# A change to a kernel

A Trainium2 kernel in Tile for eight cores. Each change is traced through the code before it is run; then its result is given, and at the end why.

## The inputs

From the reference program:

~~~python
kernel_name = 'mk_adj_resnorm_d2_adj_r2_5b0937'
~~~

The reference program's inputs, by name, type and shape, before any split over the cores:

~~~text
x: bfloat16 [16, 512, 128]
adj: bfloat16 [512, 512]
L0_gnn_W1: bfloat16 [256, 128]
L0_gnn_b1: bfloat16 [256]
L0_gnn_g1: bfloat16 [256]
L0_gnn_be1: bfloat16 [256]
L0_gnn_W2: bfloat16 [128, 256]
L0_gnn_b2: bfloat16 [128]
L0_gnn_g2: bfloat16 [128]
L0_gnn_be2: bfloat16 [128]
L1_gnn_alpha_train: bfloat16 [512]
L1_gnn_w: bfloat16 [128, 128]
L1_gnn_d: bfloat16 [128]
L1_gnn_fc_in_w: bfloat16 [128, 128]
L1_gnn_fc_in_b: bfloat16 [128]
~~~

## The kernel

This version passes the check below.

~~~python
import concourse.bass as bass
import concourse.tile as tile
from concourse import mybir
from concourse.kernels.custom_comms.operand import DstId, get_peer_info, remote_transfer
from concourse.libnrt import ArmIdentity
from math import comb
BF = mybir.dt.bfloat16
F32 = mybir.dt.float32
ALU = mybir.AluOpType
ACT = mybir.ActivationFunctionType
AX = mybir.AxisListType
EPS = 1e-5
DT = 0.125
SH = 0.125
GROUPS = [list(range(8))]
BY_LOGICAL = {ArmIdentity(k, n=128).logical: ArmIdentity(k, n=128).pa for k in range(128)}
def input_shard_spec():
    return {"x": (("core_a", "core_b", "hbm"), None, None)}
def kernel(tc, ins, outs):
    nc = tc.nc
    out = outs[0]
    V, S, P, T = nc.vector, nc.scalar, nc.gpsimd, nc.tensor
    with tc.sbuf_pool(name="c", bufs=1) as sb, tc.psum_pool(name="pm", bufs=8) as pm:
        def st(shape, dt, name):
            return sb.tile(shape, dt, name=name)
        def bank(nm, dt=F32):
            return pm.tile([128, 512 if dt == F32 else 1024], dt, name=nm, tag="bank")
        wn = st([128, 128], BF, "wn")
        vec = st([8, 128], BF, "vec")
        al = st([128, 4], BF, "al")
        A = st([128, 4, 512], BF, "A")
        X = st([128, 2, 512], BF, "X")
        w1n = st([128, 2, 128], BF, "w1n")
        w2n = st([128, 256], BF, "w2n")
        fcw = st([128, 128], BF, "fcw")
        ident = st([128, 128], BF, "ident")
        ident2 = st([128, 128], BF, "ident2")
        dI = st([128, 128], BF, "dI")
        ones = st([128, 128], BF, "ones")
        mones = st([128, 1], BF, "mones")
        Cb = st([128, 128], BF, "Cb")
        ex1 = st([128, 2, 3], F32, "ex1")
        ex2 = st([128, 3], F32, "ex2")
        ev1 = st([128, 8, 6], F32, "ev1")
        ev2 = st([128, 8, 3], F32, "ev2")
        GX2 = st([128, 8, 4, 64], BF, "GX2")
        GX3 = st([128, 8, 4, 64], BF, "GX3")
        G3 = st([128, 4, 512], BF, "G3")
        every = [st([128, 8, 512], BF, f"every{b}") for b in range(2)]
        pid = nc.tensor.partition_id()
        coefs = sorted({comb(k, j) for k in range(8) for j in range(k + 1)})
        sid = {c: st([128, 128], BF, f"sid{c}") for c in coefs + [9]}
        fcs = {c: st([128, 128], BF, f"fcs{c}") for c in sorted({comb(8, j) for j in range(9)})}
        with tc.collective(replica_groups=GROUPS, shared_outs=[ev1[:], ev2[:], GX2[:], GX3[:], every[0][:], every[1][:]], sems=10) as cc, \
                tc.manual_schedule():
            S.preload_act_table_set("natural_log_exp_and_others")
            adj = ins["adj"].rearrange("(p k) m -> p k m", k=4)
            nc.sync.dma_start(A[:, 0:2, :], adj[:, 0:2, :])
            nc.scalar.dma_start(A[:, 2:4, :], adj[:, 2:4, :])
            nc.sync.dma_start(X[:], ins["x"].rearrange("b (p k) d -> p b (k d)", k=4))
            nc.sync.dma_start(w1n[:], ins["L0_gnn_W1"].rearrange("(c p) d -> p c d", c=2))
            nc.sync.dma_start(al[:], ins["L1_gnn_alpha_train"].rearrange("(p k) -> p k", k=4))
            nc.sync.dma_start(wn[:], ins["L1_gnn_w"][:, :])
            nc.sync.dma_start(vec[4:5, :], ins["L1_gnn_d"][:].unsqueeze(0))
            nc.sync.dma_start(vec[0:2, :], ins["L0_gnn_g1"].rearrange("(c p) -> c p", c=2))
            nc.sync.dma_start(vec[2:4, :], ins["L0_gnn_be1"].rearrange("(c p) -> c p", c=2))
            nc.sync.dma_start(vec[5:6, :], ins["L1_gnn_fc_in_b"][:].unsqueeze(0))
            nc.sync.dma_start(vec[6:7, :], ins["L0_gnn_g2"][:].unsqueeze(0))
            nc.sync.dma_start(vec[7:8, :], ins["L0_gnn_be2"][:].unsqueeze(0))
            V.memset(ones[:], 1.0)
            V.memset(mones[:], -1.0)
            V.memset(ex1[:], 1.0)
            V.memset(ex2[:], 1.0)
            eps = st([128, 1], F32, "eps")
            V.memset(eps[:], EPS)
            shb = st([128, 1], F32, "shb")
            V.memset(shb[:], SH)
            P.affine_select(out=ident[:], in_=ones[:], compare_op=ALU.is_equal, fill=0.0, base=0,
                            pattern=[[-1, 128]], channel_multiplier=1)
            nc.gpsimd.dma_start(fcw[:], ins["L1_gnn_fc_in_w"][:, :])
            nc.gpsimd.dma_start(w2n[:], ins["L0_gnn_W2"][:, :])
            wide = ones[:].unsqueeze(1).to_broadcast([128, 4, 128])
            def warm(n, nm, half=False):
                wb = bank(nm)
                for _ in range(n):
                    T.matmul(wb[:], lhsT=ones[:], rhs=wide, start=True, stop=True)
                if half:
                    T.matmul(wb[:, 0:256], lhsT=ones[:], rhs=wide[:, 0:2, :], start=True, stop=True)
            warm(5, "w0", True)
            A4 = A[:].rearrange("p k (q j) -> p k j q", j=4)
            rs = st([128, 4], F32, "rs")
            junkA = st([128, 512], BF, "junkA")
            Ad = st([128, 4, 128], BF, "Ad")
            dps = bank("dps")
            ats = [bank(f"at{j}", BF) for j in range(4)]
            V.tensor_scalar(Cb[:], ident[:], 1.0 / 128, None, ALU.subtract)
            V.tensor_scalar(dI[:], ident[:], -1.0, None, ALU.mult)
            V.tensor_scalar(ident2[:], ident[:], 2.0, None, ALU.mult)
            sl = list(sid)
            for c in sl[:10]:
                V.tensor_scalar(sid[c][:], Cb[:], DT * c, None, ALU.mult)
            for k in range(4):
                P.affine_select(out=Ad[:, k, :], in_=A4[:, k, k, :], compare_op=ALU.is_equal, fill=0.0, base=0,
                                pattern=[[-1, 128]], channel_multiplier=1)
                if k % 2 == 0:
                    S.activation(junkA[:], A[:, k, :], ACT.Copy, accum_out=rs[:, k:k + 1])
                else:
                    V.tensor_reduce(rs[:, k:k + 1], A[:, k, :], AX.X, ALU.add)
            first = [True]
            def colsum(k):
                for j in range(4):
                    T.matmul(dps[:, j:j + 1], lhsT=A4[:, k, j, :], rhs=ones[:, 0:1], start=first[0], stop=False,
                             skip_group_check=True)
                    first[0] = False
            def tposeA(j, k):
                T.transpose(ats[j][:, k * 128:(k + 1) * 128], A4[:, k, j, :], ident[:])
            for k in range(2):
                colsum(k)
                for j in range(4):
                    tposeA(j, k)
            for k in range(2, 4):
                colsum(k)
            for j in range(4):
                T.matmul(dps[:, j:j + 1], lhsT=Ad[:, j, :], rhs=mones[:], start=False, stop=True, skip_group_check=True)
            for j in range(4):
                for k in range(2, 4):
                    tposeA(j, k)
            deg = st([128, 4], F32, "deg")
            dinv = st([128, 4], F32, "dinv")
            V.scalar_tensor_tensor(deg[:], dps[:, 0:4], 1.0, rs[:, 0:4], ALU.add, ALU.add)
            S.activation(deg[:], deg[:], ACT.Ln)
            S.activation(dinv[:], deg[:], ACT.Exp, scale=-0.5)
            AT = st([128, 4, 512], BF, "AT")
            for j in range(3):
                S.copy(AT[:, j, :], ats[j][:, 0:512])
            ab = st([128, 4], F32, "ab")
            S.activation(ab[:], al[:], ACT.Exp, scale=-1.0)
            Xs = st([128, 2, 4, 128], BF, "Xs")
            Xv = X[:].rearrange("p b (k d) -> p b k d", k=4)
            dR = st([128, 4, 128], BF, "dR")
            for k in range(4):
                V.tensor_scalar(Xs[:, 0, k, :], Xv[:, 0, k, :], dinv[:, k:k + 1], None, ALU.mult)
            for k in range(4):
                V.tensor_scalar(dR[:, k, :], ident[:], dinv[:, k:k + 1], None, ALU.mult)
            V.tensor_copy(AT[:, 3, :], ats[3][:, 0:512])
            V.tensor_scalar(ab[:], ab[:], 1.0, 2.0 / DT, ALU.add, ALU.mult)
            for k in range(2):
                P.tensor_scalar(Xs[:, 1, k, :], Xv[:, 1, k, :], dinv[:, k:k + 1], None, ALU.mult)
            V.tensor_scalar(Xs[:, 1, 2, :], Xv[:, 1, 2, :], dinv[:, 2:3], None, ALU.mult)
            V.reciprocal(ab[:], ab[:])
            V.tensor_scalar(Xs[:, 1, 3, :], Xv[:, 1, 3, :], dinv[:, 3:4], None, ALU.mult)
            G = st([128, 4, 512], BF, "G")
            G4 = G[:].rearrange("p k (q j) -> p k j q", j=4)
            for k in range(4):
                P.tensor_tensor(A4[:, k, k, :], A4[:, k, k, :], ident[:], ALU.subtract)
            P.tensor_scalar(G[:, 3, :], A[:, 3, :], ab[:, 3:4], None, ALU.mult)
            drow = st([128, 512], F32, "drow")
            aggT = st([128, 2, 512], BF, "aggT")
            wT = st([128, 128], BF, "wT")
            w1T = st([128, 256], BF, "w1T")
            tp = bank("tp", BF)
            T.transpose(tp[:, 256:384], w1n[:, 0, :], ident[:])
            T.transpose(tp[:, 384:512], w1n[:, 1, :], ident[:])
            T.transpose(tp[:, 0:128], wn[:], ident[:])
            agg = [bank("agg0")]
            def agg_id(b):
                for j in range(4):
                    T.matmul(agg[b][:, j * 128:(j + 1) * 128], lhsT=Xs[:, b, j, :], rhs=ident[:],
                             start=(j == 0), stop=False, skip_group_check=True)
            def agg_mm(b, j):
                T.matmul(agg[b][:], lhsT=Xs[:, b, j, :], rhs=AT[:, j, :], start=False, stop=(j == 3), skip_group_check=True)
            agg_id(0)
            for j in range(2):
                agg_mm(0, j)
            drp = bank("drp")
            T.matmul(drp[:], lhsT=ones[:], rhs=dR[:].rearrange("p k q -> p (k q)"), start=True, stop=True)
            for j in range(2, 4):
                agg_mm(0, j)
            S.copy(drow[:], drp[:])
            S.copy(w1T[:], tp[:, 256:512])
            for k in (0, 1):
                S.activation(G[:, k, :], A[:, k, :], ACT.Copy, scale=ab[:, k:k + 1])
            asum = st([128, 2], F32, "asum")
            ahl = st([128, 2], BF, "ahl")
            def scale_agg(b):
                V.tensor_tensor_reduce(aggT[:, b, :], agg[b][:], drow[:], 1.0, 0.0, ALU.mult, ALU.add, asum[:, b:b + 1])
            fm = st([128, 1], F32, "fm")
            fb = st([128, 1], F32, "fb")
            V.tensor_reduce(fm[:], fcw[:], AX.X, ALU.add)
            scale_agg(0)
            V.tensor_scalar(G[:, 2, :], A[:, 2, :], ab[:, 2:3], None, ALU.mult)
            agg.append(bank("agg1"))
            agg_id(1)
            for j in range(4):
                agg_mm(1, j)
            tv = bank("tv", BF)
            T.transpose(tv[:, 0:8], vec[:], ident[0:8, 0:8])
            T.transpose(tv[:, 512:640], w2n[:, 0:128], ident[:])
            T.transpose(tv[:, 640:768], w2n[:, 128:256], ident[:])
            h1 = {}
            bs = st([128, 2, 2, 6], F32, "bs")
            def do_w1(b):
                for c in range(2):
                    h1[c, b] = bank(f"h1{c}{b}")
                    T.matmul(h1[c, b][:], lhsT=w1T[:, c * 128:(c + 1) * 128], rhs=aggT[:, b, :], start=True, stop=True)
            do_w1(0)
            scale_agg(1)
            vc = st([128, 8], F32, "vc")
            V.tensor_copy(vc[:], tv[:, 0:8])
            ssq = st([128, 2], F32, "ssq")
            junk1 = st([128, 512], BF, "junk1")
            S.activation(junk1[:], h1[0, 0][:], ACT.Square, scale=1.0 / 32, accum_out=ssq[:, 0:1])
            V.tensor_tensor(asum[:, 0:1], asum[:, 0:1], asum[:, 1:2], ALU.add)
            V.bn_stats(bs[:, 1, 0, :], h1[1, 0][:])
            do_w1(1)
            V.tensor_copy(ahl[:, 0:1], asum[:, 0:1])
            V.tensor_tensor(ahl[:, 1:2], asum[:, 0:1], ahl[:, 0:1], ALU.subtract)
            smp = bank("smp")
            T.matmul(smp[:, 0:1], lhsT=w1T[:, 0:128], rhs=ahl[:, 0:1], start=True, stop=False)
            T.matmul(smp[:, 0:1], lhsT=w1T[:, 0:128], rhs=ahl[:, 1:2], start=False, stop=True)
            S.activation(junk1[:], h1[0, 1][:], ACT.Square, scale=1.0 / 32, accum_out=ssq[:, 1:2])
            xtp = bank("xtp", BF)
            for b in range(2):
                for k in range(4):
                    T.transpose(xtp[:, b * 512 + k * 128:b * 512 + (k + 1) * 128], Xv[:, b, k, :], ident[:])
            V.bn_stats(bs[:, 1, 1, :], h1[1, 1][:])
            m2 = st([128, 1], F32, "m2")
            V.tensor_scalar(ex1[:, 0, 1:2], smp[:, 0:1], 1.0 / 1024, None, ALU.mult)
            V.tensor_tensor(m2[:], ex1[:, 0, 1:2], ex1[:, 0, 1:2], ALU.mult)
            V.bn_aggr(ex1[:, 1, 1:3], bs[:, 1].rearrange("p b s -> p (b s)"))
            V.scalar_tensor_tensor(ex1[:, 0, 2:3], ssq[:, 0:1], ssq[:, 1:2], m2[:], ALU.add, ALU.subtract)
            inc1 = cc.remote_dma_broadcast_einops(ev1[:], ex1[:].rearrange("p c s -> p (c s)"),
                                                  remote_sem=cc.sems[0], repeat="R p f -> S p R f")
            cc.wait_inc(cc.sems[0], inc1, acquire=[ev1[:]])
            hs = st([128, 2, 2, 512], BF, "hs")
            for b in range(2):
                S.activation(hs[:, 0, b, :], h1[0, b][:], ACT.Copy, scale=vc[:, 0:1])
            V.tensor_scalar(hs[:, 1, 0, :], h1[1, 0][:], vc[:, 1:2], None, ALU.mult)
            S.activation(hs[:, 1, 1, :], h1[1, 1][:], ACT.Copy, scale=vc[:, 1:2])
            V.tensor_copy(wT[:], tp[:, 0:128])
            dc = st([128, 1], F32, "dc")
            V.tensor_scalar(dc[:], vc[:, 4:5], 0.0, 1.0, ALU.max, ALU.min)
            wTd = st([128, 128], BF, "wTd")
            V.tensor_scalar(wTd[:], wT[:], dc[:], None, ALU.mult)
            xT = st([128, 2, 512], BF, "xT")
            w2T = st([128, 256], BF, "w2T")
            S.copy(w2T[:], tv[:, 512:768])
            GT = st([128, 4, 512], BF, "GT")
            gs = st([128, 2, 4, 64], BF, "gs")
            gts = [bank(f"gt{h}", BF) for h in range(2)]
            for h in range(2):
                for jj in range(2):
                    for k in range(4):
                        o = jj * 512 + k * 128
                        T.transpose(gts[h][:, o:o + 128], G4[:, k, h * 2 + jj, :], ident[:])
            wp = bank("wp")
            T.matmul(wp[:, 0:128], lhsT=wT[:], rhs=wTd[:], start=True, stop=False)
            T.matmul(wp[:, 0:128], lhsT=ident[:], rhs=dI[:], start=False, stop=True)
            D = st([128, 128], BF, "D")
            S.copy(GT[:, 0:2, :].rearrange("p j n -> p (j n)"), gts[0][:])
            V.tensor_copy(GT[:, 2:4, :].rearrange("p j n -> p (j n)"), gts[1][:])
            warm(2, "w3")
            Pq = st([128, 10, 128], BF, "Pq")
            D2 = st([128, 128], BF, "D2")
            def Pk(k):
                return Pq[:, k if k < 4 else k + 1, :]
            P.tensor_copy(Pk(0), Cb[:])
            P.tensor_scalar(fb[:], vc[:, 5:6], 1.0 / SH, None, ALU.mult)
            P.tensor_tensor(fm[:], fb[:], fm[:], ALU.subtract)
            P.tensor_scalar(fm[:], fm[:], 1.0 / 128, None, ALU.mult)
            for c in fcs:
                P.tensor_scalar(fcs[c][:], fcw[:], fm[:], float(c), ALU.add, ALU.mult)
            for c in sl[10:]:
                P.tensor_scalar(sid[c][:], Cb[:], DT * c, None, ALU.mult)
            def gpow(i):
                gp = bank(f"gp{i}")
                for j in range(4):
                    for k in range(4):
                        rhs = GT[:, k, bass.ds(pid * 64, 64)] if i == 0 else gs[:, 0, k, :]
                        T.matmul(gp[:, j * 64:(j + 1) * 64], lhsT=G4[:, k, j, :], rhs=rhs, start=(k == 0), stop=(k == 3))
                return gp
            S.activation(D[:], wp[:, 0:128], ACT.Copy, scale=DT)
            gp0 = gpow(0)
            p1 = wp
            T.matmul(p1[:, 128:256], lhsT=ident[:], rhs=Cb[:], start=True, stop=False, skip_group_check=True)
            T.matmul(p1[:, 128:256], lhsT=D[:], rhs=Cb[:], start=False, stop=True, skip_group_check=True)
            T.matmul(p1[:, 256:384], lhsT=ident2[:], rhs=D[:], start=False, stop=False, skip_group_check=True)
            T.matmul(p1[:, 256:384], lhsT=D[:], rhs=D[:], start=False, stop=True, skip_group_check=True)
            mv1 = st([128, 2, 2], F32, "mv1")
            sd1 = st([128, 2], F32, "sd1")
            rs1 = st([128, 2], F32, "rs1")
            mg1 = st([128, 2], F32, "mg1")
            u1 = st([128, 2], F32, "u1")
            for c in range(2):
                V.bn_aggr(mv1[:, c, :], ev1[:, :, 3 * c:3 * c + 3])
            S.activation(rs1[:], mv1[:, :, 1], ACT.Ln, bias=eps[:])
            V.tensor_tensor(mg1[:], mv1[:, :, 0], vc[:, 0:2], ALU.mult)
            S.activation(sd1[:], rs1[:], ACT.Exp, scale=0.5)
            S.activation(rs1[:], rs1[:], ACT.Exp, scale=-0.5)
            for c in range(2):
                V.scalar_tensor_tensor(u1[:, c:c + 1], sd1[:, c:c + 1], vc[:, 2 + c:3 + c], mg1[:, c:c + 1], ALU.mult, ALU.subtract)
            hT = st([128, 2, 2, 512], BF, "hT")
            w2s = st([128, 256], BF, "w2s")
            o2 = {}
            bs2 = st([128, 2, 6], F32, "bs2")
            def relu(c, b):
                V.tensor_scalar(hT[:, c, b, :], hs[:, c, b, :], u1[:, c:c + 1], 0.0, ALU.add, ALU.max)
            def do_w2(b):
                o2[b] = bank(f"o2{b}")
                for c in (0, 1):
                    T.matmul(o2[b][:], lhsT=w2s[:, c * 128:(c + 1) * 128], rhs=hT[:, c, b, :], start=(c == 0), stop=(c == 1))
            for c in range(2):
                S.activation(w2s[:, c * 128:(c + 1) * 128], w2T[:, c * 128:(c + 1) * 128], ACT.Copy, scale=rs1[:, c:c + 1])
            relu(0, 0)
            relu(1, 0)
            relu(1, 1)
            relu(0, 1)
            do_w2(0)
            do_w2(1)
            S.copy(Pk(1), p1[:, 128:256])
            S.copy(D2[:], p1[:, 256:384])
            S.copy(gs[:, 0, :, :].rearrange("p j c -> p (j c)"), gp0[:, 0:256])
            S.activation(xT[:].rearrange("p b n -> p (b n)"), xtp[:], ACT.Identity, bias=vc[:, 7:8])
            p2 = bank("p2")
            T.matmul(p2[:, 0:256], lhsT=ident[:], rhs=Pq[:, 0:2, :], start=True, stop=False, skip_group_check=True)
            T.matmul(p2[:, 0:256], lhsT=D2[:], rhs=Pq[:, 0:2, :], start=False, stop=True, skip_group_check=True)
            T.matmul(p2[:, 256:384], lhsT=ident2[:], rhs=D2[:], start=False, stop=False, skip_group_check=True)
            T.matmul(p2[:, 256:384], lhsT=D2[:], rhs=D2[:], start=False, stop=True, skip_group_check=True)
            S.copy(Pq[:, 2:5, :].rearrange("p k e -> p (k e)"), p2[:, 0:384])
            gp1 = gpow(1)
            S.copy(gs[:, 1, :, :].rearrange("p j c -> p (j c)"), gp1[:, 0:256])
            p3 = bank("p3")
            p3o = p3[:].rearrange("p (k e) -> p k e", k=4)
            T.matmul(p3o, lhsT=ident[:], rhs=Pq[:, 0:4, :], start=True, stop=False)
            T.matmul(p3o, lhsT=Pq[:, 4, :], rhs=Pq[:, 0:4, :], start=False, stop=True)
            S.copy(Pq[:, 5:9, :].rearrange("p k e -> p (k e)"), p3[:])
            V.bn_stats(bs2[:, 0, :], o2[0][:])
            V.bn_stats(bs2[:, 1, :], o2[1][:])
            V.bn_aggr(ex2[:, 1:3], bs2[:].rearrange("p b s -> p (b s)"))
            inc2 = cc.remote_dma_broadcast_einops(ev2[:], ex2[:], remote_sem=cc.sems[1], repeat="R p f -> S p R f")
            cc.wait_inc(cc.sems[1], inc2, acquire=[ev2[:]])
            incg2 = cc.remote_dma_broadcast_einops(GX2[:].rearrange("p r j c -> p r (j c)"), gs[:, 0].rearrange("p j c -> p (j c)"),
                                                   remote_sem=cc.sems[2], repeat="R p f -> S p R f")
            cc.wait_inc(cc.sems[2], incg2, acquire=[GX2[:]])
            incg3 = cc.remote_dma_broadcast_einops(GX3[:].rearrange("p r j c -> p r (j c)"), gs[:, 1].rearrange("p j c -> p (j c)"),
                                                   remote_sem=cc.sems[3], repeat="R p f -> S p R f")
            cc.wait_inc(cc.sems[3], incg3, acquire=[GX3[:]])
            os2 = st([128, 2, 512], BF, "os2")
            for b in range(2):
                V.tensor_scalar(os2[:, b, :], o2[b][:], vc[:, 6:7], None, ALU.mult)
            z = {}
            for b in range(2):
                for h in range(2):
                    z[b, h] = bank(f"z{b}{h}")
            for b in range(2):
                for k in range(4):
                    T.matmul(z[b, k // 2][:, (k % 2) * 128:(k % 2 + 1) * 128], lhsT=xT[:, b, k * 128:(k + 1) * 128], rhs=Cb[:],
                             start=(k % 2 == 0), stop=False, skip_group_check=True)
            M = st([128, 9, 128], BF, "M")
            def do_M(i, jjs=range(3), mp=None):
                mp = mp or bank(f"mp{i}")
                for jj in jjs:
                    j = 3 * i + jj
                    o = mp[:, jj * 128:(jj + 1) * 128]
                    T.matmul(o, lhsT=fcs[comb(8, j)][:], rhs=Pk(8 - j), start=(jj == jjs[0] and len(jjs) > 1), stop=(j == 8), skip_group_check=True)
                    for q in range(0, 8 - j):
                        cq = comb(q + j, j)
                        if j == 0 and q == 0:
                            cq = 9
                        T.matmul(o, lhsT=sid[cq][:], rhs=Pk(q), start=False, stop=(q == 7 - j), skip_group_check=True)
                return mp
            def evac_M(i, mp):
                V.tensor_copy(M[:, 3 * i:3 * i + 3, :].rearrange("p j e -> p (j e)"), mp[:, 0:384])
            mp2 = do_M(2)
            p4 = bank("p4")
            T.matmul(p4[:, 0:128], lhsT=ident[:], rhs=Pk(4), start=True, stop=False)
            T.matmul(p4[:, 0:128], lhsT=Pq[:, 4, :], rhs=Pk(4), start=False, stop=True)
            mp1 = do_M(1)
            mv2 = st([128, 2], F32, "mv2")
            s2 = st([128, 1], F32, "s2")
            mg2 = st([128, 1], F32, "mg2")
            V.bn_aggr(mv2[:], ev2[:])
            V.tensor_tensor(mg2[:], mv2[:, 0:1], vc[:, 6:7], ALU.mult)
            S.activation(s2[:], mv2[:, 1:2], ACT.Ln, bias=eps[:])
            S.activation(s2[:], s2[:], ACT.Exp, scale=-0.5)
            S.copy(Pk(8), p4[:, 0:128])
            oT = st([128, 2, 512], BF, "oT")
            for b in range(2):
                V.tensor_scalar(oT[:, b, :], os2[:, b, :], mg2[:], s2[:], ALU.subtract, ALU.mult)
            S.copy(M[:, 6:9, :].rearrange("p j e -> p (j e)"), mp2[:, 0:384])
            def do_z(b):
                for k in range(4):
                    T.matmul(z[b, k // 2][:, (k % 2) * 128:(k % 2 + 1) * 128], lhsT=oT[:, b, k * 128:(k + 1) * 128], rhs=Cb[:],
                             start=False, stop=True, skip_group_check=True)
            def ln_stats(zd, za, ss, b6, ja):
                nd, na = len(zd), len(za)
                for g in range(max(nd, na)):
                    if g < nd:
                        V.bn_stats(b6[:, g, :], zd[g])
                    if g < na:
                        S.activation(ja[:], za[g], ACT.Square, scale=128 ** -0.5, accum_out=ss[:, nd + g, 1:2])
                for g in range(nd):
                    V.bn_aggr(ss[:, g, :], b6[:, g, :])
            def layernorm(zd, za, dst, shift, nm):
                nd, na = len(zd), len(za)
                ss = st([128, nd + na, 2], F32, f"ss{nm}")
                b6 = st([128, nd, 6], F32, f"b6{nm}")
                ja = st([128, 128], BF, f"ja{nm}")
                ln_stats(zd, za, ss, b6, ja)
                S.activation(ss[:, :, 1], ss[:, :, 1], ACT.Ln, bias=eps[:])
                S.activation(ss[:, :, 1], ss[:, :, 1], ACT.Exp, scale=-0.5)
                for g in range(max(nd, na)):
                    if g < nd:
                        V.tensor_scalar(dst(g), zd[g], ss[:, g, 1:2], shift, ALU.mult, ALU.add)
                    if g < na:
                        S.activation(dst(nd + g), za[g], ACT.Copy, bias=shift, scale=ss[:, nd + g, 1:2])
            def blk(t, i):
                return t[:, i * 128:(i + 1) * 128]
            y = st([128, 2, 4, 128], BF, "y")
            do_z(0)
            do_z(1)
            mp0 = do_M(0, (2, 1))
            for b in range(2):
                layernorm([blk(z[b, 0], 0), blk(z[b, 0], 1)], [blk(z[b, 1], 0), blk(z[b, 1], 1)],
                          lambda g: y[:, b, g, :], SH, f"a{b}")
            for j in range(4):
                P.tensor_copy(G3[:, j, :].rearrange("p (r c) -> p r c", r=8), GX3[:, :, j, :])
            U = st([128, 3, 2, 512], BF, "U")
            def do_u(i, b):
                up = bank(f"u{i}{b}")
                for j in range(4):
                    rhs = GT[:, j, :] if i == 1 else GX2[:, :, j, :]
                    T.matmul(up[:], lhsT=y[:, b, j, :], rhs=rhs, start=(j == 0), stop=(j == 3))
                if i == 1:
                    V.tensor_copy(U[:, i, b, :], up[:])
                else:
                    S.copy(U[:, i, b, :], up[:])
            def do_yT(b):
                yp = bank(f"yp{b}", BF)
                for k in range(4):
                    T.transpose(yp[:, k * 128:(k + 1) * 128], y[:, b, k, :], ident[:])
                V.tensor_copy(U[:, 0, b, :], yp[:, 0:512])
            Zp = {}
            Zs = {}
            def reg(stage, b, k):
                if (stage, b) == (0, 1):
                    return blk(Zp[stage, b, k], 0)
                return blk(Zp[stage, b, k // 2], k % 2)
            def do_m(stage, b, ks=range(4), ii=range(3)):
                own = (stage, b) == (0, 1)
                for k in ks:
                    if ii[0] == 0 and (own or k % 2 == 0):
                        Zp[stage, b, k if own else k // 2] = bank(f"Z{stage}{b}{k}")
                for i in ii:
                    for k in ks:
                        T.matmul(reg(stage, b, k), lhsT=U[:, i, b, k * 128:(k + 1) * 128], rhs=M[:, 3 * stage + i, :],
                                 start=((own or k % 2 == 0) and i == 0), stop=(stage == 2 and i == 2), skip_group_check=True)
            def do_app(stage, b, ks=range(4)):
                for k in ks:
                    for j in range(4):
                        T.matmul(reg(stage, b, k), lhsT=G3[:, j, k * 128:(k + 1) * 128], rhs=Zs[stage + 1, b][:, j, :], start=False, stop=(j == 3),
                                 skip_group_check=True)
            def evac(stage, b):
                zs = Zs[stage, b] = st([128, 4, 128], BF, f"Zs{stage}{b}")
                V.tensor_copy(zs[:, 0:2, :].rearrange("p k e -> p (k e)"), Zp[stage, b, 0][:, 0:256])
                S.copy(zs[:, 2:4, :].rearrange("p k e -> p (k e)"), Zp[stage, b, 1][:, 0:256])
            o_sb = [st([128, 4, 128], BF, f"o_sb{b}") for b in range(2)]
            ov = out.rearrange("(r b) (p k) d -> p r b (k d)", b=2, k=4)
            def gather(b, pieces):
                flat = o_sb[b][:].rearrange("p k d -> p (k d)")
                parts = [(1, 4), (4, 8)]
                for arm in tc.SwitchCoreId([mybir.EngineType.Pool, mybir.EngineType.SP], n=128):
                    r = arm.logical % 8
                    pa0 = BY_LOGICAL[arm.logical - r]
                    for lo, hi, *sems in pieces:
                        for (q0, q1), sem in zip(parts, sems):
                            if q0 <= r < q1:
                                cc.remote_dma_fused([remote_transfer(
                                    dst_ids=[DstId(rid=pa0.rid, pnc=pa0.pnc)], dma_engine_mask=get_peer_info(arm.pa, pa0).peer_dma_mask,
                                    remote_sem=cc.sems[sem].sem, src=flat[:, lo:hi], dst=every[b][:, r, lo:hi])])
                    if r == 0:
                        for lo, hi, *sems in pieces:
                            for (q0, q1), sem in zip(parts, sems):
                                total = sum(bin(get_peer_info(BY_LOGICAL[arm.logical + q], pa0).peer_dma_mask).count("1") for q in range(q0, q1))
                                cc.wait_inc(cc.sems[sem], total, acquire=[every[b][:, q0:q1, lo:hi]], expected_ns=1500)
                                nc.sync.dma_start(ov[:, q0:q1, b, lo:hi], every[b][:, q0:q1, lo:hi])
            do_u(1, 0)
            do_yT(0)
            do_M(0, (0,), mp0)
            do_u(2, 0)
            evac_M(1, mp1)
            do_u(1, 1)
            do_m(2, 0)
            evac(2, 0)
            do_yT(1)
            evac_M(0, mp0)
            do_m(1, 0)
            do_app(1, 0)
            evac(1, 0)
            do_m(0, 0)
            do_app(0, 0)
            ss0 = st([128, 4, 2], F32, "ss0")
            b60 = st([128, 2, 6], F32, "b60")
            ja0 = st([128, 128], BF, "ja0")
            ln_stats([reg(0, 0, 0), reg(0, 0, 1)], [reg(0, 0, 2), reg(0, 0, 3)], ss0, b60, ja0)
            S.activation(ss0[:, :, 1], ss0[:, :, 1], ACT.Ln, bias=eps[:])
            S.activation(ss0[:, :, 1], ss0[:, :, 1], ACT.Exp, scale=-0.5)
            do_u(2, 1)
            for k in range(2):
                V.tensor_scalar(o_sb[0][:, k, :], reg(0, 0, k), ss0[:, k, 1:2], None, ALU.mult)
                S.activation(o_sb[0][:, k + 2, :], reg(0, 0, k + 2), ACT.Copy, scale=ss0[:, k + 2, 1:2])
            nc.sync.dma_start(ov[:, 0, 0, :], o_sb[0][:].rearrange("p k d -> p (k d)"))
            gather(0, [(0, 512, 4, 5)])
            do_m(2, 1, ii=(0, 1))
            do_m(1, 1, ii=(0, 1))
            do_m(2, 1, ii=(2,))
            evac(2, 1)
            do_m(1, 1, ii=(2,))
            do_m(0, 1, ii=(0,))
            do_app(1, 1)
            evac(1, 1)
            do_m(0, 1, ii=(1, 2))
            do_app(0, 1)
            ssf = st([128, 4, 2], F32, "ssf")
            b6f = st([128, 4, 6], F32, "b6f")
            def f_std(h):
                sv = ssf[:, 2 * h:2 * h + 2, 1]
                S.activation(sv, sv, ACT.Ln, bias=eps[:])
                S.activation(sv, sv, ACT.Exp, scale=-0.5)
            def f_norm(k):
                if k % 2 == 0:
                    V.tensor_scalar(o_sb[1][:, k, :], reg(0, 1, k), ssf[:, k, 1:2], None, ALU.mult)
                else:
                    S.activation(o_sb[1][:, k, :], reg(0, 1, k), ACT.Copy, scale=ssf[:, k, 1:2])
            V.bn_stats(b6f[:, 0, :], reg(0, 1, 0))
            S.activation(ja0[:], reg(0, 1, 1), ACT.Square, scale=128 ** -0.5, accum_out=ssf[:, 1, 1:2])
            V.bn_aggr(ssf[:, 0, :], b6f[:, 0, :])
            f_std(0)
            for k in (2, 3):
                V.bn_stats(b6f[:, k, :], reg(0, 1, k))
            f_norm(0)
            f_norm(1)
            for k in (2, 3):
                V.bn_aggr(ssf[:, k, :], b6f[:, k, :])
            f_std(1)
            f_norm(2)
            f_norm(3)
            nc.sync.dma_start(ov[:, 0, 1, :], o_sb[1][:].rearrange("p k d -> p (k d)"))
            gather(1, [(0, 256, 6, 7), (256, 512, 8, 9)])
~~~

## The check

Each version is built for the chip and then run in the instruction-level simulator with its race detector on. The run must end, and the outputs must be finite and agree with the reference within bounds. A version can fail by a data race, a semaphore race, a deadlock, NaN or inf, wrong values, a read of memory that it has not written, or a refusal by the build. The simulator fills memory that was never written with NaN and refuses most reads of bytes that still belong to an earlier tile. Tile gives a tile its slot at its first write; tiles of one tag take their slots in the order in which the code first writes them, while other ready work may be reordered; a deadlock over slots is found when the kernel is built.

## Change 1, to the kernel above

~~~diff
--- before.py
+++ after.py
@@ -131,29 +131,32 @@
             S.activation(deg[:], deg[:], ACT.Ln)
             S.activation(dinv[:], deg[:], ACT.Exp, scale=-0.5)
             AT = st([128, 4, 512], BF, "AT")
-            for j in range(3):
-                S.copy(AT[:, j, :], ats[j][:, 0:512])
             ab = st([128, 4], F32, "ab")
-            S.activation(ab[:], al[:], ACT.Exp, scale=-1.0)
             Xs = st([128, 2, 4, 128], BF, "Xs")
             Xv = X[:].rearrange("p b (k d) -> p b k d", k=4)
             dR = st([128, 4, 128], BF, "dR")
-            for k in range(4):
-                V.tensor_scalar(Xs[:, 0, k, :], Xv[:, 0, k, :], dinv[:, k:k + 1], None, ALU.mult)
-            for k in range(4):
+            def xs(E, b, k):
+                E.tensor_scalar(Xs[:, b, k, :], Xv[:, b, k, :], dinv[:, k:k + 1], None, ALU.mult)
+            V.tensor_copy(AT[:, 0, :], ats[0][:, 0:512])
+            for k in range(2):
+                S.activation(dR[:, k, :], ident[:], ACT.Copy, scale=dinv[:, k:k + 1])
+            for k in range(2, 4):
                 V.tensor_scalar(dR[:, k, :], ident[:], dinv[:, k:k + 1], None, ALU.mult)
-            V.tensor_copy(AT[:, 3, :], ats[3][:, 0:512])
-            V.tensor_scalar(ab[:], ab[:], 1.0, 2.0 / DT, ALU.add, ALU.mult)
             for k in range(2):
-                P.tensor_scalar(Xs[:, 1, k, :], Xv[:, 1, k, :], dinv[:, k:k + 1], None, ALU.mult)
-            V.tensor_scalar(Xs[:, 1, 2, :], Xv[:, 1, 2, :], dinv[:, 2:3], None, ALU.mult)
-            V.reciprocal(ab[:], ab[:])
-            V.tensor_scalar(Xs[:, 1, 3, :], Xv[:, 1, 3, :], dinv[:, 3:4], None, ALU.mult)
+                xs(V, 0, k)
+            for k in range(2, 4):
+                xs(P, 0, k)
+            S.copy(AT[:, 1, :], ats[1][:, 0:512])
+            for j in range(2, 4):
+                V.tensor_copy(AT[:, j, :], ats[j][:, 0:512])
+            xs(P, 1, 0)
+            for k in range(1, 4):
+                xs(V, 1, k)
             G = st([128, 4, 512], BF, "G")
             G4 = G[:].rearrange("p k (q j) -> p k j q", j=4)
-            for k in range(4):
+            for k in (0, 2, 1, 3):
                 P.tensor_tensor(A4[:, k, k, :], A4[:, k, k, :], ident[:], ALU.subtract)
-            P.tensor_scalar(G[:, 3, :], A[:, 3, :], ab[:, 3:4], None, ALU.mult)
+            P.tensor_scalar(G[:, 1, :], A[:, 1, :], ab[:, 1:2], None, ALU.mult)
             drow = st([128, 512], F32, "drow")
             aggT = st([128, 2, 512], BF, "aggT")
             wT = st([128, 128], BF, "wT")
@@ -169,17 +172,17 @@
                              start=(j == 0), stop=False, skip_group_check=True)
             def agg_mm(b, j):
                 T.matmul(agg[b][:], lhsT=Xs[:, b, j, :], rhs=AT[:, j, :], start=False, stop=(j == 3), skip_group_check=True)
-            agg_id(0)
-            for j in range(2):
-                agg_mm(0, j)
             drp = bank("drp")
             T.matmul(drp[:], lhsT=ones[:], rhs=dR[:].rearrange("p k q -> p (k q)"), start=True, stop=True)
-            for j in range(2, 4):
+            agg_id(0)
+            for j in range(4):
                 agg_mm(0, j)
             S.copy(drow[:], drp[:])
+            S.activation(ab[:], al[:], ACT.Exp, scale=-1.0)
             S.copy(w1T[:], tp[:, 256:512])
-            for k in (0, 1):
-                S.activation(G[:, k, :], A[:, k, :], ACT.Copy, scale=ab[:, k:k + 1])
+            V.tensor_scalar(ab[:], ab[:], 1.0, 2.0 / DT, ALU.add, ALU.mult)
+            V.reciprocal(ab[:], ab[:])
+            S.activation(G[:, 0, :], A[:, 0, :], ACT.Copy, scale=ab[:, 0:1])
             asum = st([128, 2], F32, "asum")
             ahl = st([128, 2], BF, "ahl")
             def scale_agg(b):
@@ -193,10 +196,6 @@
             agg_id(1)
             for j in range(4):
                 agg_mm(1, j)
-            tv = bank("tv", BF)
-            T.transpose(tv[:, 0:8], vec[:], ident[0:8, 0:8])
-            T.transpose(tv[:, 512:640], w2n[:, 0:128], ident[:])
-            T.transpose(tv[:, 640:768], w2n[:, 128:256], ident[:])
             h1 = {}
             bs = st([128, 2, 2, 6], F32, "bs")
             def do_w1(b):
@@ -206,32 +205,37 @@
             do_w1(0)
             scale_agg(1)
             vc = st([128, 8], F32, "vc")
-            V.tensor_copy(vc[:], tv[:, 0:8])
             ssq = st([128, 2], F32, "ssq")
             junk1 = st([128, 512], BF, "junk1")
+            m2 = st([128, 1], F32, "m2")
             S.activation(junk1[:], h1[0, 0][:], ACT.Square, scale=1.0 / 32, accum_out=ssq[:, 0:1])
-            V.tensor_tensor(asum[:, 0:1], asum[:, 0:1], asum[:, 1:2], ALU.add)
+            do_w1(1)
             V.bn_stats(bs[:, 1, 0, :], h1[1, 0][:])
-            do_w1(1)
-            V.tensor_copy(ahl[:, 0:1], asum[:, 0:1])
-            V.tensor_tensor(ahl[:, 1:2], asum[:, 0:1], ahl[:, 0:1], ALU.subtract)
+            S.activation(asum[:, 0:1], asum[:, 0:1], ACT.Identity, bias=asum[:, 1:2])
+            S.copy(ahl[:, 0:1], asum[:, 0:1])
+            S.activation(ahl[:, 1:2], ahl[:, 0:1], ACT.Identity, bias=asum[:, 0:1], scale=-1.0)
             smp = bank("smp")
             T.matmul(smp[:, 0:1], lhsT=w1T[:, 0:128], rhs=ahl[:, 0:1], start=True, stop=False)
             T.matmul(smp[:, 0:1], lhsT=w1T[:, 0:128], rhs=ahl[:, 1:2], start=False, stop=True)
             S.activation(junk1[:], h1[0, 1][:], ACT.Square, scale=1.0 / 32, accum_out=ssq[:, 1:2])
+            S.activation(ex1[:, 0, 1:2], smp[:, 0:1], ACT.Copy, scale=1.0 / 1024)
+            S.activation(m2[:], smp[:, 0:1], ACT.Square, scale=1.0 / 1024)
+            tv = bank("tv", BF)
+            T.transpose(tv[:, 0:8], vec[:], ident[0:8, 0:8])
+            T.transpose(tv[:, 512:640], w2n[:, 0:128], ident[:])
+            T.transpose(tv[:, 640:768], w2n[:, 128:256], ident[:])
+            S.copy(vc[:], tv[:, 0:8])
             xtp = bank("xtp", BF)
             for b in range(2):
                 for k in range(4):
                     T.transpose(xtp[:, b * 512 + k * 128:b * 512 + (k + 1) * 128], Xv[:, b, k, :], ident[:])
             V.bn_stats(bs[:, 1, 1, :], h1[1, 1][:])
-            m2 = st([128, 1], F32, "m2")
-            V.tensor_scalar(ex1[:, 0, 1:2], smp[:, 0:1], 1.0 / 1024, None, ALU.mult)
-            V.tensor_tensor(m2[:], ex1[:, 0, 1:2], ex1[:, 0, 1:2], ALU.mult)
             V.bn_aggr(ex1[:, 1, 1:3], bs[:, 1].rearrange("p b s -> p (b s)"))
             V.scalar_tensor_tensor(ex1[:, 0, 2:3], ssq[:, 0:1], ssq[:, 1:2], m2[:], ALU.add, ALU.subtract)
             inc1 = cc.remote_dma_broadcast_einops(ev1[:], ex1[:].rearrange("p c s -> p (c s)"),
                                                   remote_sem=cc.sems[0], repeat="R p f -> S p R f")
             cc.wait_inc(cc.sems[0], inc1, acquire=[ev1[:]])
+            V.tensor_scalar(G[:, 3, :], A[:, 3, :], ab[:, 3:4], None, ALU.mult)
             hs = st([128, 2, 2, 512], BF, "hs")
             for b in range(2):
                 S.activation(hs[:, 0, b, :], h1[0, b][:], ACT.Copy, scale=vc[:, 0:1])
@@ -375,7 +379,7 @@
             p4 = bank("p4")
             T.matmul(p4[:, 0:128], lhsT=ident[:], rhs=Pk(4), start=True, stop=False)
             T.matmul(p4[:, 0:128], lhsT=Pq[:, 4, :], rhs=Pk(4), start=False, stop=True)
-            mp1 = do_M(1)
+            mp1 = do_M(1, (1, 0))
             mv2 = st([128, 2], F32, "mv2")
             s2 = st([128, 1], F32, "s2")
             mg2 = st([128, 1], F32, "mg2")
@@ -419,6 +423,7 @@
             y = st([128, 2, 4, 128], BF, "y")
             do_z(0)
             do_z(1)
+            do_M(1, (2,), mp1)
             mp0 = do_M(0, (2, 1))
             for b in range(2):
                 layernorm([blk(z[b, 0], 0), blk(z[b, 0], 1)], [blk(z[b, 1], 0), blk(z[b, 1], 1)],
~~~

### Trace

Step 1. Hunks in order.
- Hunk 1a (after `dinv`): the evacuation of `ats[0..3]` into `AT` is split anew (V, S, V, V). `dR` is split between S and V; `Xs` goes through a helper `xs(E, b, k)` on V or P. The early Exp, affine and reciprocal on `ab` are deleted here.
- Hunk 1b: the diagonal subtraction on P runs in order 0, 2, 1, 3. P now makes `G[:, 1, :]` from `A[:, 1, :]` and `ab[:, 1:2]`, where it made `G[:, 3, :]`.
- Hunk 2: the first write of `drp` comes before that of `agg0` (tag "bank"). The three `ab` instructions reappear after `S.copy(drow[:], drp[:])`. S makes only `G[:, 0, :]`.
- Hunk 3: the `tv` transposes are removed from before `do_w1(0)`.
- Hunk 4: the `asum`/`ahl`/`m2`/`ex1[:, 0, 1:2]` arithmetic moves from V to S; `tv` is first written after `smp`; `vc` is copied by S; V makes `G[:, 3, :]` after `wait_inc`.
- Hunks 5 and 6: `do_M(1)` becomes `do_M(1, (1, 0))`, then `do_M(1, (2,), mp1)` after `do_z(1)`.

Step 2. `Xs`, `dR` and `AT` coverage. Batch 0: `xs(V, 0, k)` for k = 0, 1 and `xs(P, 0, k)` for k = 2, 3. Batch 1: `xs(P, 1, 0)`, then V for k = 1, 2, 3. All eight blocks are written, and their readers `agg_id` and `agg_mm` are coded later. `dR` blocks 0, 1 come from S and 2, 3 from V, before the `drp` matmul. `AT` rows 0, 2, 3 come from V and 1 from S. The P operands `Xv`, `dinv` and `Xs` are all SBUF tiles, so the Trainium skill's page on PSUM, which bars GpSimd from that memory, is respected. Nothing is left unwritten here.

Step 3. `G` coverage. Row 0 is made by S in hunk 2, row 1 by P in hunk 1b, row 2 by the unchanged `V.tensor_scalar(G[:, 2, :], ...)`, and row 3 by V in hunk 4. All four rows precede the `gts` transposes. The subtraction for k = 1 precedes the row 1 scaling on the same P queue, and `A[:, 1, :]` is a SBUF tile filled by DMA. The remaining operand of row 1 is `ab[:, 1:2]`. Who writes it before this read?

Step 4. Following `ab` through the new text. `ab = st([128, 4], F32, "ab")` only declares the tile. The deleted lines are `S.activation(ab[:], al[:], ACT.Exp, scale=-1.0)`, `V.tensor_scalar(ab[:], ab[:], 1.0, 2.0 / DT, ...)` and `V.reciprocal(ab[:], ab[:])`, which formerly stood before the P scaling. In the new text the order is:
- `ab` declared;
- `AT`, `dR`, `Xs` work;
- P subtractions for 0, 2, 1, 3;
- `P.tensor_scalar(G[:, 1, :], A[:, 1, :], ab[:, 1:2], None, ALU.mult)`;
- `tp` transposes, `drp` matmul, `agg_id(0)`, `agg_mm(0, 0..3)`, `S.copy(drow[:], drp[:])`;
- `S.activation(ab[:], al[:], ACT.Exp, scale=-1.0)`, the first write of `ab`;
- the V affine and the V reciprocal.

Could the read be deferred by sitting in a function called later? It is a bare statement beside the subtraction loop, not inside a `def`. Could another line write `ab` under a view? `ab` is not rearranged or aliased anywhere, and it has its own name in a pool with `bufs=1`. Dependencies are recorded from the order of accesses, so the P read has no earlier writer to wait for. The later `S.activation` is instead held behind that read as a write after a read. The read therefore comes before every write on every schedule that honours the recorded order: it meets a tile that was never written, and that has not even been given its slot by a first write. This one is a definite fault.

Step 5. What the fault would carry on to, if the read were let through: memory never written is NaN, so `G[:, 1, :]` would be NaN. It would pass through the `gts` transposes into `GT` and on into `gpow`. The read itself comes before any of that arithmetic.

Step 6. The other users of `ab`. `G[:, 0, :]` on S follows the V reciprocal in code. `G[:, 2, :]` and `G[:, 3, :]` on V follow it too. Only the P line is ahead of the writes.

Step 7. PSUM slots. First writes run `w0`, `dps`, `at0..at3`, `tp`, `drp`: eight. Then `agg0` needs a release, and `w0` has no reader, so its slot frees. `agg1` takes the `dps` slot, whose last reader is the `deg` instruction. The four `h1` tiles take those of `at0..at3`, freed by the `AT` copies. `smp`, `tv` and `xtp` follow and can use `drp`, `agg0` and `agg1`, whose readers are `S.copy(drow...)` and the two `scale_agg` calls. Live then are `tp`, four `h1`, `smp`, `tv`, `xtp`: exactly eight. `gt0` needs `smp`, released by the two S activations coded earlier. `gt1` needs an `h1`, freed by the `hs` copies, which need `vc`, coded earlier. No cycle shows.

Step 8. The S chain for the sums. `asum[:, 0:1]` gets `asum[:, 1:2]` as bias after `scale_agg(1)`. `ahl[:, 0:1]` is its bf16 copy, and `ahl[:, 1:2]` is `asum - ahl[:, 0:1]` through `scale=-1.0` with the fp32 bias. `Square` of `smp / 1024` gives the same `m2`. ScalarE may read PSUM. The values agree with the old ones.

Step 9. `vc` is read first by `hs`, after `S.copy(vc[:], tv[:, 0:8])`. That closes the moved copy.

Step 10. `do_M(1, (1, 0))`: `jjs[0]` is 1, so j = 4 starts with `start=True`, clearing the bank's bits. Then j = 3 uses `start=False` on columns 0 to 127, whose bits are clear, so it overwrites. The later call with `(2,)` has length 1, so no start is given; columns 256 to 383 still have clear bits, since no other tile owns the bank. The Trainium skill's PSUM page gives just this rule of overwriting where the bit is clear. `evac_M(1, mp1)` follows all three. Correct.

Step 11. Weighing. The slot order, the sums, `vc` and the split of `do_M` hold. The P read of `ab[:, 1:2]` precedes the first write of that tile on every schedule and is met first, ahead of any NaN in a later result. The forecast is a failure by a read of memory that was never written.

Verdict before the run: it reads memory that it has not written, or goes out of bounds (chance of passing: 3 in 100).

### Result

The version read memory that it had not written, or went out of bounds.

~~~text
concourse.bass_interp.WorkerFailure: Worker process crashed during simulation: 1 (exit code 1), 2 (exit code 1), 3 (exit code 1), 4 (exit code 1), 5 (exit code 1), 6 (exit code 1), 7 (exit code 1), 8 (exit code 1)
Worker 1 raised RuntimeError: Attempt to read data for sbuf tensor ab_250 (id: 55) accessed memory that's uninitialized
(The other workers' errors are in this exception's `raised`, and on stderr.)
~~~

## Trying a fix

Step 4 found this fault: the message's `ab_250` is the tile `ab`, read uninitialized on workers 1 to 8 by the P line for `G[:, 1, :]`. A repair must place that read behind `V.reciprocal`; moving only the P line keeps the late `ab` chain.

~~~diff
--- before.py
+++ after.py
@@ -157,5 +157,4 @@
             for k in (0, 2, 1, 3):
                 P.tensor_tensor(A4[:, k, k, :], A4[:, k, k, :], ident[:], ALU.subtract)
-            P.tensor_scalar(G[:, 1, :], A[:, 1, :], ab[:, 1:2], None, ALU.mult)
             drow = st([128, 512], F32, "drow")
             aggT = st([128, 2, 512], BF, "aggT")
@@ -183,4 +182,5 @@
             V.tensor_scalar(ab[:], ab[:], 1.0, 2.0 / DT, ALU.add, ALU.mult)
             V.reciprocal(ab[:], ab[:])
+            P.tensor_scalar(G[:, 1, :], A[:, 1, :], ab[:, 1:2], None, ALU.mult)
             S.activation(G[:, 0, :], A[:, 0, :], ACT.Copy, scale=ab[:, 0:1])
             asum = st([128, 2], F32, "asum")
~~~

All readers of `ab` now follow the Exp, the affine and the reciprocal, and row 1 of `G` is still written before the `gts` transposes. P waits for V, V for S and S for the `drp` matmul; none of these needs later P work, so no cycle forms. No tile is added. The remaining risk is a fault in the new bank order, the S sums or the split `do_M`, which the read hid; each traces clean. Chance of passing: 91 in 100.

The patched version passed the check.

The passing run confirms that the early read was the only fault the check meets, though the patched version was not run on a chip. The patch cures it: row 1 of `G` now waits for the finished `ab`, an order that the data need, and no part of the change is given up. The cause says "read uninitialized on workers 1 to 8"; the message reports eight crashes but prints the read for Worker 1 alone. The bank order, the ScalarE sums and the split `do_M` passed only together.

## Why change 1 failed

The deciding rule is that a dependency follows written order: a read coded ahead of every write of its tile has nothing to wait for, and the later write waits behind the read. It rests on how Tile records accesses. Before the change, the Exp, the affine and `V.reciprocal` all stood above the Pool scaling of row 3. A chip would likewise multiply row 1 by whatever bytes lay there, so `G` would be wrong: harm, not run.

The trace in hindsight. The forecast was right. Step 4 decided it, by listing the new order from the declaration of `ab` to its first write. Recounting the `Xs`, `dR`, `AT` and `G` rows, the bank order and the `do_M` columns gives the same numbers. Those counts hold, but step 7's "`gt0` needs `smp`" and "`gt1` needs an `h1`" are narrower than the code: `tp` and `tv` too are last read by lines coded before the `gts` transposes, so which slot each takes is not settled. Step 4's remark that the tile "has not even been given its slot by a first write" is not settled either: the build went through and the message speaks only of uninitialized memory. The NaN path of step 5 was not run, since the read stopped the simulation first. The patched version passed with the bank order, the sums on ScalarE and the split `do_M` of steps 7, 8 and 10 unchanged, which supports them in the simulator and as a whole, not each alone.

To carry over. When a change moves instructions that write a tile further down, find every reader of that tile on every engine and check that each still stands below the writes whose values it needs; here the Pool scaling of one row of `G` was left above.
